# A whole decoder layer (causal self-attention, clipped cross-attention with layer norm, ternary/int8 FFN) written as a hand-synchronised five-engine pipeline over 16 token tiles

A Trainium2 kernel in raw Bass, reviewed for correctness before it was run.

## The reference

~~~python
import numpy as np
import jax
import jax.numpy as jnp
def _softmax(x, axis=-1):
    return jax.nn.softmax(x, axis=axis)
def _gelu(x):
    return jax.nn.gelu(x, approximate=True)
def _silu(x):
    return jax.nn.silu(x)
def _sigmoid(x):
    return jax.nn.sigmoid(x)
def _layernorm(x, axis=-1, eps=1e-05):
    m = jnp.mean(x, axis=axis, keepdims=True)
    v = jnp.var(x, axis=axis, keepdims=True)
    return (x - m) / jnp.sqrt(v + eps)
def _scatter_add(tgt, idx, src, axis=0):
    return tgt.at[idx].add(src)
def _segment_sum(src, seg, n):
    return jax.ops.segment_sum(src, seg, n)
kernel_name = 'mk_decoder_preln_d1_seqx_r8_d8efdd'
def setup_inputs(seed: int=0):
    np.random.seed(seed)
    _w = jnp.asarray
    def _rec_inputs():
        import jax
        import jax.numpy as jnp
        _rk = jax.random.key(seed)
        x = -0.0003929 + 0.9999 * jax.random.normal(jax.random.fold_in(_rk, 1), (32, 64, 256), jnp.float32)
        _lenS = 64 - jax.random.randint(jax.random.fold_in(_rk, 7), (32,), 0, max(1, 64 // 4) + 1, jnp.int32)
        _lenS2 = 64 - jax.random.randint(jax.random.fold_in(_rk, 8), (32,), 0, max(1, 64 // 4) + 1, jnp.int32)
        _ctx_2048P = jax.random.normal(jax.random.fold_in(_rk, 11), (32, 16, 256), jnp.float32)
        _ctx_2048c = jax.random.dirichlet(jax.random.fold_in(_rk, 511), 0.3 * jnp.ones((16,), jnp.float32), (32, 64))
        _ctx_2048t = jnp.einsum('bsk,bkd->bsd', _ctx_2048c, _ctx_2048P)
        _ctx_2048t = _ctx_2048t * jax.lax.rsqrt(jnp.mean(jnp.square(_ctx_2048t)) + 1e-12) * 0.953939
        ctx_2048 = -0.000514642 + 1.00011 * (_ctx_2048t + 0.3 * jax.random.normal(jax.random.fold_in(_rk, 611), (32, 64, 256), jnp.float32))
        _validS = jnp.arange(64)[None, :] < _lenS[:, None]
        _validS2 = jnp.arange(64)[None, :] < _lenS2[:, None]
        _causal = jnp.tril(jnp.ones((64, 64), dtype=bool))
        mask_BxS2_ik0 = jnp.where(jnp.broadcast_to(_validS2[:, :], (32, 64)), 0, 1).astype(jnp.int32)
        return (x, ctx_2048, mask_BxS2_ik0)
    x, ctx_2048, mask_BxS2_ik0 = _rec_inputs()
    def _L0_attn_setup():
        import jax, jax.numpy as jnp
        import numpy as np
        EMBED_DIM = 256
        NUM_HEADS = 16
        HEAD_DIM = EMBED_DIM // NUM_HEADS
        B, T = (2, 256)
        key = jax.random.key(seed)
        ks = jax.random.split(key, 5)
        s = 1.0 / np.sqrt(EMBED_DIM)
        return {'x': jax.random.normal(ks[0], (B, T, EMBED_DIM), dtype=jnp.float32), 'Wq': jax.random.uniform(ks[1], (EMBED_DIM, EMBED_DIM), jnp.float32, -s, s), 'Wk': jax.random.uniform(ks[2], (EMBED_DIM, EMBED_DIM), jnp.float32, -s, s), 'Wv': jax.random.uniform(ks[3], (EMBED_DIM, EMBED_DIM), jnp.float32, -s, s), 'Wo': jax.random.uniform(ks[4], (EMBED_DIM, EMBED_DIM), jnp.float32, -s, s)}
    _L0_attn_all = _L0_attn_setup()
    _L0_attn_in = {k: v for k, v in _L0_attn_all.items() if k in ('Wq', 'Wk', 'Wv', 'Wo')}
    del _L0_attn_all
    def _L0_xattn_setup():
        import jax, jax.numpy as jnp
        import numpy as np
        import math
        H = 256
        NH = 16
        HD = H // NH
        EPS_LN = 1e-05
        RES_SCALE_MAX = 0.3
        def _nan_clean(x, lim=10000.0):
            return jnp.nan_to_num(x, nan=0.0, posinf=lim, neginf=-lim)
        key = jax.random.key(seed)
        ks = jax.random.split(key, 12)
        B, S, T = (4, 256, 32)
        std = 1.0 / math.sqrt(H)
        return {'hidden_states': jax.random.normal(ks[0], (B, S, H), jnp.float32), 'audio_tokens': jax.random.normal(ks[1], (B, T, H), jnp.float32), 'attention_mask': jax.random.randint(ks[2], (B, T), 0, 2, jnp.int32), 'Wq': jax.random.normal(ks[3], (H, H), jnp.float32) * std, 'bq': jnp.zeros((H,), jnp.float32), 'Wk': jax.random.normal(ks[4], (H, H), jnp.float32) * std, 'bk': jnp.zeros((H,), jnp.float32), 'Wv': jax.random.normal(ks[5], (H, H), jnp.float32) * std, 'bv': jnp.zeros((H,), jnp.float32), 'Wo': jax.random.normal(ks[6], (H, H), jnp.float32) * std, 'bo': jnp.zeros((H,), jnp.float32), 'ln_gamma': jnp.ones((H,), jnp.float32), 'ln_beta': jnp.zeros((H,), jnp.float32), 'residual_scale': jnp.float32(0.05)}
    _L0_xattn_all = _L0_xattn_setup()
    _L0_xattn_in = {k: v for k, v in _L0_xattn_all.items() if k in ('Wq', 'bq', 'Wk', 'bk', 'Wv', 'bv', 'Wo', 'bo', 'ln_gamma', 'ln_beta', 'residual_scale')}
    del _L0_xattn_all
    def _L0_ffn_setup():
        import jax, jax.numpy as jnp
        import numpy as np
        EPS = 1e-05
        def _quant_weight(w):
            scale = jnp.clip(jnp.mean(jnp.abs(w)), EPS, None)
            wq = jnp.clip(jnp.round(w / scale), -1.0, 1.0) * scale
            return w + jax.lax.stop_gradient(wq - w)
        def _quant_act(x):
            scale = 127.0 / jnp.clip(jnp.max(jnp.abs(x), axis=-1, keepdims=True), EPS, None)
            xq = jnp.clip(jnp.round(x * scale), -128.0, 127.0) / scale
            return x + jax.lax.stop_gradient(xq - x)
        def bitlinear(x, w):
            return jnp.einsum('btc,oc->bto', _quant_act(x), _quant_weight(w))
        key = jax.random.key(seed)
        k1, k2, k3 = jax.random.split(key, 3)
        B, T, C, F = (2, 512, 256, 1024)
        x = jax.random.normal(k1, (B, T, C), dtype=jnp.float32)
        w_gate_up = jax.random.normal(k2, (2 * F, C), dtype=jnp.float32) * 0.02
        w_down = jax.random.normal(k3, (C, F), dtype=jnp.float32) * 0.02
        return {'x': x, 'w_gate_up': w_gate_up, 'w_down': w_down}
    _L0_ffn_all = _L0_ffn_setup()
    _L0_ffn_in = {k: v for k, v in _L0_ffn_all.items() if k in ('w_gate_up', 'w_down')}
    del _L0_ffn_all
    return {'x': x, 'ctx_2048': ctx_2048, 'mask_BxS2_ik0': mask_BxS2_ik0, 'L0_attn_Wq': _L0_attn_in['Wq'], 'L0_attn_Wk': _L0_attn_in['Wk'], 'L0_attn_Wv': _L0_attn_in['Wv'], 'L0_attn_Wo': _L0_attn_in['Wo'], 'L0_xattn_Wq': _L0_xattn_in['Wq'], 'L0_xattn_bq': _L0_xattn_in['bq'], 'L0_xattn_Wk': _L0_xattn_in['Wk'], 'L0_xattn_bk': _L0_xattn_in['bk'], 'L0_xattn_Wv': _L0_xattn_in['Wv'], 'L0_xattn_bv': _L0_xattn_in['bv'], 'L0_xattn_Wo': _L0_xattn_in['Wo'], 'L0_xattn_bo': _L0_xattn_in['bo'], 'L0_xattn_ln_gamma': _L0_xattn_in['ln_gamma'], 'L0_xattn_ln_beta': _L0_xattn_in['ln_beta'], 'L0_xattn_residual_scale': _L0_xattn_in['residual_scale'], 'L0_ffn_w_gate_up': _L0_ffn_in['w_gate_up'], 'L0_ffn_w_down': _L0_ffn_in['w_down']}
def reference(x, ctx_2048, mask_BxS2_ik0, L0_attn_Wq, L0_attn_Wk, L0_attn_Wv, L0_attn_Wo, L0_xattn_Wq, L0_xattn_bq, L0_xattn_Wk, L0_xattn_bk, L0_xattn_Wv, L0_xattn_bv, L0_xattn_Wo, L0_xattn_bo, L0_xattn_ln_gamma, L0_xattn_ln_beta, L0_xattn_residual_scale, L0_ffn_w_gate_up, L0_ffn_w_down):
    import jax
    import jax.numpy as jnp
    def _L0_attn_ref(x, Wq, Wk, Wv, Wo):
        import jax, jax.numpy as jnp
        import numpy as np
        EMBED_DIM = 256
        NUM_HEADS = 16
        HEAD_DIM = EMBED_DIM // NUM_HEADS
        B, T = (2, 256)
        Bsz, Tlen, C = x.shape
        H, D = (NUM_HEADS, HEAD_DIM)
        def proj(W):
            return (x @ W.T).reshape(Bsz, Tlen, H, D).transpose(0, 2, 1, 3)
        q, k, v = (proj(Wq), proj(Wk), proj(Wv))
        att = jnp.einsum('bhqd,bhkd->bhqk', q, k) / jnp.sqrt(jnp.float32(D))
        causal = jnp.tril(jnp.ones((Tlen, Tlen), dtype=bool))
        att = jnp.where(causal, att, -jnp.inf)
        att = jax.nn.softmax(att, axis=-1)
        out = jnp.einsum('bhqk,bhkd->bhqd', att, v)
        out = out.transpose(0, 2, 1, 3).reshape(Bsz, Tlen, C)
        return out @ Wo.T
    def _L0_xattn_ref(hidden_states, audio_tokens, attention_mask, Wq, bq, Wk, bk, Wv, bv, Wo, bo, ln_gamma, ln_beta, residual_scale):
        import jax, jax.numpy as jnp
        import numpy as np
        import math
        H = 256
        NH = 16
        HD = H // NH
        EPS_LN = 1e-05
        RES_SCALE_MAX = 0.3
        def _nan_clean(x, lim=10000.0):
            return jnp.nan_to_num(x, nan=0.0, posinf=lim, neginf=-lim)
        B, S, _ = hidden_states.shape
        T = audio_tokens.shape[1]
        hs = _nan_clean(hidden_states).astype(jnp.float32)
        at = _nan_clean(audio_tokens).astype(jnp.float32)
        def proj(x, W, b, L):
            y = x @ W.T + b
            return y.reshape(B, L, NH, HD).transpose(0, 2, 1, 3)
        q = _nan_clean(proj(hs, Wq, bq, S))
        k = _nan_clean(proj(at, Wk, bk, T))
        v = _nan_clean(proj(at, Wv, bv, T))
        scale = max(math.sqrt(HD), 1e-08)
        scores = jnp.einsum('bhsd,bhtd->bhst', q, k) / scale
        scores = jnp.clip(scores, -50.0, 50.0)
        scores = jnp.nan_to_num(scores, nan=0.0, posinf=50.0, neginf=-50.0)
        attend = (attention_mask.astype(jnp.float32) > 0.5)[:, None, None, :]
        scores = jnp.where(attend, scores, -10000.0)
        scores = jnp.clip(scores, -50.0, 50.0)
        probs = jax.nn.softmax(scores, axis=-1)
        probs = jnp.nan_to_num(probs, nan=0.0, posinf=1.0, neginf=0.0)
        probs = probs / (probs.sum(axis=-1, keepdims=True) + 1e-08)
        ctx = jnp.einsum('bhst,bhtd->bhsd', probs, v)
        ctx = ctx.transpose(0, 2, 1, 3).reshape(B, S, H)
        delta = _nan_clean(ctx @ Wo.T + bo)
        rs = jnp.clip(residual_scale, 0.0, RES_SCALE_MAX)
        delta = rs * delta
        mu = delta.mean(axis=-1, keepdims=True)
        var = jnp.mean((delta - mu) ** 2, axis=-1, keepdims=True)
        delta = (delta - mu) / jnp.sqrt(var + EPS_LN) * ln_gamma + ln_beta
        return delta
    def _L0_ffn_ref(x, w_gate_up, w_down):
        import jax, jax.numpy as jnp
        import numpy as np
        EPS = 1e-05
        def _quant_weight(w):
            scale = jnp.clip(jnp.mean(jnp.abs(w)), EPS, None)
            wq = jnp.clip(jnp.round(w / scale), -1.0, 1.0) * scale
            return w + jax.lax.stop_gradient(wq - w)
        def _quant_act(x):
            scale = 127.0 / jnp.clip(jnp.max(jnp.abs(x), axis=-1, keepdims=True), EPS, None)
            xq = jnp.clip(jnp.round(x * scale), -128.0, 127.0) / scale
            return x + jax.lax.stop_gradient(xq - x)
        def bitlinear(x, w):
            return jnp.einsum('btc,oc->bto', _quant_act(x), _quant_weight(w))
        h = bitlinear(x, w_gate_up)
        a, b = jnp.split(h, 2, axis=-1)
        h = jax.nn.silu(a) * b
        return bitlinear(h, w_down)
    x = x + _L0_attn_ref(_layernorm(x, axis=-1), L0_attn_Wq, L0_attn_Wk, L0_attn_Wv, L0_attn_Wo)
    x = x + _L0_xattn_ref(_layernorm(x, axis=-1), ctx_2048, mask_BxS2_ik0, L0_xattn_Wq, L0_xattn_bq, L0_xattn_Wk, L0_xattn_bk, L0_xattn_Wv, L0_xattn_bv, L0_xattn_Wo, L0_xattn_bo, L0_xattn_ln_gamma, L0_xattn_ln_beta, L0_xattn_residual_scale)
    x = x + _L0_ffn_ref(_layernorm(x, axis=-1), L0_ffn_w_gate_up, L0_ffn_w_down)
    return x
_drawn_inputs = setup_inputs
def setup_inputs(seed=0):
    import zlib
    import numpy as np
    out = dict(_drawn_inputs(seed))
    spreads = {'L0_xattn_bq': (0.0, 0.1),
     'L0_xattn_bk': (0.0, 0.8),
     'L0_xattn_bv': (0.0, 0.1),
     'L0_xattn_bo': (0.0, 0.1),
     'L0_xattn_ln_gamma': (1.0, 0.2),
     'L0_xattn_ln_beta': (0.0, 0.1)}
    factors = {'L0_attn_Wq': 2.888, 'L0_attn_Wk': 2.791, 'L0_ffn_w_gate_up': 8.0, 'L0_ffn_w_down': 7.782}
    for name, (base, spread) in spreads.items():
        noise = np.random.default_rng([zlib.crc32(name.encode()), seed]).standard_normal(out[name].shape)
        drawn = base * np.exp(spread * noise) if base else spread * noise
        out[name] = jnp.asarray(drawn.astype(out[name].dtype))
    for name, factor in factors.items():
        out[name] = (out[name] * factor).astype(out[name].dtype)
    return out
~~~

## The kernel

A first version; none has passed the check yet.

The kernel runs the full layer on tiles of 128 tokens. Four pipeline stages are in flight at once: input norm for tile i+3, self-attention for i+2, cross-attention for i+1 and the FFN for i. Heads are handled in pairs through block-diagonal K and V. Self-attention gets its row maxima from a first score pass and adds them, split into bf16 high and low parts, together with the causal mask through one extra matmul. FFN activations and weights become exact small integers in bf16, and their scales are applied after the matmuls. All eight PSUM banks are reused by hand, and one counting semaphore per event orders the engines.

~~~python
from contextlib import ExitStack
import numpy as np
import concourse.bass as bass
from concourse import mybir
F32 = mybir.dt.float32
BF16 = mybir.dt.bfloat16
I32 = mybir.dt.int32
ALU = mybir.AluOpType
ACT = mybir.ActivationFunctionType
AX = mybir.AxisListType
P = 128
B, S, C = 32, 64, 256
NT = B * S // P
NB = P // S
CC = C // P
H, D = 16, 16
NP = H // 2
PC = NP // CC
VW = 2 * D + 2
F = 1024
FC = F // P
HALF = F // 2
BANK = 512
SCALE = 1.0 / float(np.sqrt(D))
CLIP = 50.0 / SCALE
BIG = 1e30
EPS = 1e-5
ROUND = 1.5 * 2.0 ** 23
QMAX = 127.0
RS_MAX = 0.3
def decoder_layer(nc, xs, ctxT, mask, wq1, wk1, wv1, wo1, wq2, wk2, wv2, wo2, bq, bk, bv, bo, gamma, beta, rscale,
                  wgu, wdn, out):
    ctx = ExitStack()
    with ctx:
        def sb(name, shape, dt=F32):
            return ctx.enter_context(nc.sbuf_tensor(name, shape, dt))
        def sem(name):
            return ctx.enter_context(nc.semaphore(name))
        w_sb = {n: sb(n, [P, CC, C]) for n in ("wq1", "wk1", "wv1", "wo1", "wq2", "wk2", "wv2", "wo2")}
        wgu_f = sb("wgu_f", [P, CC, 2 * F])
        wdn_f = sb("wdn_f", [P, FC, C])
        wgu_q = sb("wgu_q", [P, CC, 2 * F], BF16)
        wdn_q = sb("wdn_q", [P, FC, C], BF16)
        bq_sb, bk_sb, bkm = sb("bq_sb", [P, CC]), sb("bk_sb", [P, CC]), sb("bkm", [P, CC, 2])
        bv_sb, bo_sb, bors = sb("bv_sb", [P, C]), sb("bo_sb", [P, C]), sb("bors", [P, C])
        gamma_sb, beta_sb = sb("gamma_sb", [P, C]), sb("beta_sb", [P, C])
        rs_in, rs_sb = sb("rs_in", [P, 1]), sb("rs_sb", [P, 1])
        mask_sb, hi_all, hi_cur = sb("mask_sb", [P, B], I32), sb("hi_all", [P, B]), sb("hi_cur", [P, NB])
        ident, identb = sb("ident", [P, P]), sb("identb", [P, P], BF16)
        ones = sb("ones", [P, P])
        head = sb("head", [P, 2])
        causal_q = sb("causal_q", [P, 2 * P], BF16)
        shift_l = sb("shift_l", [P, NP, 2, S], BF16)
        shift_r = sb("shift_r", [P, NB, S], BF16)
        nhalf, roundc = sb("nhalf", [P, 1]), sb("roundc", [P, 1])
        wabs, wscale, wrecip = sb("wabs", [P, 2]), sb("wscale", [P, 2]), sb("wrecip", [P, 2])
        xin, xres, xnA = sb("xin", [P, C]), sb("xres", [P, C]), sb("xnA", [P, C])
        x1, x1b, xnB = sb("x1", [P, C]), sb("x1b", [P, C]), sb("xnB", [P, C])
        x2, x2c, xnC, xrC = sb("x2", [P, C]), sb("x2c", [P, C]), sb("xnC", [P, C]), sb("xrC", [P, C])
        xqC = sb("xqC", [P, C], BF16)
        stats = {s: sb("stats" + s, [P, 6]) for s in "ABCD"}
        mv = {s: sb("mv" + s, [P, 2]) for s in "ABCD"}
        veps = {s: sb("veps" + s, [P, 1]) for s in "ABCD"}
        rstd = {s: sb("rstd" + s, [P, 1]) for s in "ABCD"}
        xnTA, xnTB, ctx_sb = sb("xnTA", [P, CC, P]), sb("xnTB", [P, CC, P]), sb("ctx_sb", [P, CC, P])
        xqT = sb("xqT", [P, CC, P], BF16)
        qT = {s: sb("qT" + s, [P, CC, NB, S]) for s in "AB"}
        kbd = {s: sb("kbd" + s, [P, CC, NB, 2, S]) for s in "AB"}
        vbd = {s: sb("vbd" + s, [P, NB, NP, VW]) for s in "AB"}
        negmax = sb("negmax", [P, H])
        nm_cat = sb("nm_cat", [P, 64], BF16)
        sclip = sb("sclip", [P, NP, NB, S])
        prob = {s: sb("prob" + s, [P, NP, NB, S]) for s in "AB"}
        dsum = sb("dsum", [P, NP, 2])
        rsum = {s: sb("rsum" + s, [P, NP, 2]) for s in "AB"}
        on = {s: sb("on" + s, [P, NP, 2, D]) for s in "AB"}
        oT = {s: sb("oT" + s, [P, CC, P]) for s in "AB"}
        yD, uD = sb("yD", [P, C]), sb("uD", [P, C])
        amax, xmul, sx, sx2 = sb("amax", [P, 2]), sb("xmul", [P, 1]), sb("sx", [P, 2]), sb("sx2", [P, 3])
        th, hh, hr = sb("th", [P, F]), sb("hh", [P, F]), sb("hr", [P, F])
        hmax, hsc = sb("hmax", [P, 2]), sb("hsc", [P, 4])
        hq = sb("hq", [P, F], BF16)
        hT = sb("hT", [P, FC, P], BF16)
        fin = sb("fin", [P, C])
        psum = ctx.enter_context(nc.psum_tensor("psum", [P, 8 * BANK], F32))
        def bank(n, width=BANK):
            return psum[:, n * BANK:n * BANK + width]
        def bank16(n, width):
            return psum[:, n * BANK:(n + 1) * BANK].bitcast(BF16)[:, 0:width]
        def four_banks(n):
            return psum[:, n * BANK:(n + PC) * BANK].rearrange("p (r w) -> p r w", r=PC)[:, :, 0:CC * P]
        s_w = {n: sem("loaded_" + n) for n in ("wk2", "wv2", "wq1", "wk1", "wv1", "wo1", "wq2", "wo2", "wgu", "wdn")}
        s_small = sem("small_inputs_loaded")
        s_chain = sem("setup_chain_dve")
        s_pchain = sem("setup_chain_pool")
        s_const = sem("constants_built")
        s_par = sem("parameters_ready")
        s_wsum = sem("weight_sums_ready")
        s_wtot = sem("weight_totals_ready")
        s_wquant = sem("weights_quantised")
        s_wscale = sem("weight_scales_ready")
        names = """x_loaded ctx_loaded xres_copied hi_copied x1b_ready x2_copied out_stored
            statsA statsB statsC statsD mvA mvB mvC mvD vepsA vepsB vepsC vepsD rstdA rstdB rstdC rstdD
            xnA_ready xnB_ready xnC_ready xn_t_A xn_t_B xq_t xnT_A_ready xnT_B_ready xqT_ready
            k2_done v2_done k2_ready v2_ready qk1_done qk1_ready v1_done v1_ready q2_done q2_ready
            smax_done negmax_ready nmhi_ready nm_ready nm_t shift_ready stA_done stB_done clip_done expA_done expB_done
            pvA_done pvB_done dsum_ready rsumA_ready rsumB_ready onA_ready onB_ready o_t_A o_t_B oTA_ready oTB_ready
            yA_done yB_done x1_ready yD_ready uD_ready x2_ready amax_ready xclip_ready sx_ready sx2_ready sx3_ready xr_ready xq_ready
            up0_done up1_done tanh0_done tanh1_done u0_done u1_done h0_done h1_done habs_done hs1_done hs2_done hs3_done
            hs4_done xk_ready hd_ready hr_done hq_done h_t hT_ready down_done fin_ready""".split()
        sems = {n: sem(n) for n in names}
        class Tiles:
            def __init__(self, eng, base):
                self.base = base
                self.kept = {} if isinstance(base, int) else {n: eng.to_reg(base + n) for n in range(1, L + 2)}
            def count(self, tile_offset):
                if isinstance(self.base, int):
                    n = min(self.base + tile_offset + 1, NT)
                    return n if n > 0 else None
                return self.kept.get(tile_offset + 1, self.base)
        def need(eng, tiles, name, tile_offset):
            n = tiles.count(tile_offset)
            if n is not None:
                eng.wait_ge(sems[name], n)
        def settled(eng):
            eng.wait_ge(s_const, 1)
        L, A, BB, CT = 3, 2, 1, 0
        def live(base, stage):
            return True if not isinstance(base, int) else 0 <= base + stage < NT
        def is_first(base, stage):
            return isinstance(base, int) and base + stage == 0
        def rounds(eng, body, before_ffn=None):
            for i in range(-3, 0):
                body(i, Tiles(eng, i))
            if before_ffn:
                before_ffn()
            with eng.Fori(0, NT - 3) as i:
                body(i, Tiles(eng, i))
            for i in range(NT - 3, NT):
                body(i, Tiles(eng, i))
        block = ctx.enter_context(nc.Block())
        @block.sync
        def _(sp):
            sp.dma_start(xin[:], xs[0]).then_inc(sems["x_loaded"], 16)
            for n, src in (("wq1", wq1), ("wk1", wk1), ("wv1", wv1)):
                sp.dma_start(w_sb[n][:], src).then_inc(s_w[n], 16)
            sp.dma_start(ctx_sb[:], ctxT[0]).then_inc(sems["ctx_loaded"], 16)
            for n, src in (("wo1", wo1), ("wk2", wk2), ("wv2", wv2), ("wq2", wq2), ("wo2", wo2)):
                sp.dma_start(w_sb[n][:], src).then_inc(s_w[n], 16)
            def body(i, t):
                if live(i, L) and not is_first(i, L):
                    need(sp, t, "xnA_ready", L - 1)
                    need(sp, t, "xres_copied", L - 1)
                    sp.dma_start(xin[:], xs[i + L]).then_inc(sems["x_loaded"], 16)
                if live(i, BB + 1) and not is_first(i, BB + 1):
                    need(sp, t, "v2_done", BB)
                    sp.dma_start(ctx_sb[:], ctxT[i + BB + 1]).then_inc(sems["ctx_loaded"], 16)
                if live(i, CT):
                    need(sp, t, "fin_ready", CT)
                    sp.dma_start(out[i + CT], fin[:]).then_inc(sems["out_stored"], 16)
            rounds(sp, body)
            sp.wait_ge(sems["out_stored"], 16 * NT)
        @block.gpsimd
        def _(pool):
            done = [0]
            def step(ins):
                done[0] += 1
                ins.then_inc(s_pchain, 1)
                pool.wait_ge(s_pchain, done[0])
            for z in (ident, identb, causal_q, shift_l, shift_r, nm_cat):
                pool.memset(z[:], 0.0).then_inc(s_pchain, 1)
                done[0] += 1
            for s in "AB":
                pool.memset(vbd[s][:], 0.0).then_inc(s_pchain, 1)
                done[0] += 1
            pool.memset(ones[:], 1.0).then_inc(s_pchain, 1)
            pool.memset(nhalf[:], -0.5).then_inc(s_pchain, 1)
            pool.memset(roundc[:], ROUND).then_inc(s_pchain, 1)
            done[0] += 3
            pool.wait_ge(s_pchain, done[0])
            for m in (ident, identb):
                step(pool.affine_select(out=m[:], in_=m[:], compare_op=ALU.not_equal, fill=1.0, base=0,
                                        pattern=[[-1, P]], channel_multiplier=1))
            for b in range(NB):
                v = causal_q[b * S:(b + 1) * S, :].rearrange("q (h k) -> q h k", k=S)
                step(pool.affine_select(out=v, in_=v, compare_op=ALU.is_ge, fill=-BIG, base=0,
                                        pattern=[[0, 2 * P // S], [-1, S]], channel_multiplier=1))
            for r in (0, 32):
                v = shift_l[r:r + H, :, :, :]
                step(pool.affine_select(out=v, in_=v, compare_op=ALU.not_equal, fill=1.0, base=0,
                                        pattern=[[-2, CC], [-2 * CC, PC], [-1, 2], [0, S]], channel_multiplier=1))
            v = shift_l[64:64 + S, :, :, :]
            step(pool.affine_select(out=v, in_=v, compare_op=ALU.is_ge, fill=-BIG, base=0,
                                    pattern=[[0, NP], [0, 2], [-1, S]], channel_multiplier=1))
            v = shift_r[64:64 + S, :, :]
            step(pool.affine_select(out=v, in_=v, compare_op=ALU.not_equal, fill=1.0, base=0,
                                    pattern=[[0, NB], [-1, S]], channel_multiplier=1))
            for s in "AB":
                pool.memset(vbd[s][0:S, :, :, 2 * D:2 * D + 1], 1.0).then_inc(s_pchain, 1)
                pool.memset(vbd[s][S:P, :, :, 2 * D + 1:2 * D + 2], 1.0).then_inc(s_pchain, 1)
                done[0] += 2
            pool.wait_ge(s_pchain, done[0])
            pool.memset(hi_cur[:], 0.0).then_inc(s_const, 1)
            pool.wait_ge(s_const, 1)
            def rsqrt(t, s, stage):
                settled(pool)
                need(pool, t, "mv" + s, stage)
                pool.tensor_scalar(veps[s][:], mv[s][:, 1:2], EPS, None, ALU.add).then_inc(sems["veps" + s], 1)
                need(pool, t, "veps" + s, stage)
                pool.tensor_tensor(rstd[s][:], veps[s][:], nhalf[:], ALU.pow).then_inc(sems["rstd" + s], 1)
            def body(i, t):
                if live(i, BB):
                    rsqrt(t, "B", BB)
                if live(i, CT):
                    rsqrt(t, "C", CT)
                    settled(pool)
                    need(pool, t, "fin_ready", CT - 1)
                    need(pool, t, "x2_ready", CT)
                    pool.tensor_copy(x2c[:], x2[:]).then_inc(sems["x2_copied"], 1)
                if live(i, BB):
                    if is_first(i, BB):
                        pool.wait_ge(s_par, 1)
                    need(pool, t, "x1_ready", BB)
                    need(pool, t, "x2_ready", BB - 1)
                    pool.tensor_tensor(x1b[:], x1[:], beta_sb[:], ALU.add).then_inc(sems["x1b_ready"], 1)
                    settled(pool)
                    need(pool, t, "clip_done", BB - 1)
                    pool.tensor_copy(hi_cur[:], hi_all[:, bass.ds((i + BB) * NB, NB)]).then_inc(sems["hi_copied"], 1)
                if live(i, L):
                    rsqrt(t, "A", L)
                if live(i, BB):
                    rsqrt(t, "D", BB)
                if live(i, L):
                    settled(pool)
                    need(pool, t, "xnA_ready", L)
                    need(pool, t, "x1_ready", L - 1)
                    pool.tensor_copy(xres[:], xin[:]).then_inc(sems["xres_copied"], 1)
            rounds(pool, body)
        @block.scalar
        def _(act):
            for dst, src in ((bq_sb, bq), (bk_sb, bk), (bv_sb, bv), (bo_sb, bo), (gamma_sb, gamma), (beta_sb, beta),
                             (rs_in, rscale), (mask_sb, mask)):
                act.dma_start(dst[:], src).then_inc(s_small, 16)
            act.dma_start(wgu_f[:], wgu).then_inc(s_w["wgu"], 16)
            act.dma_start(wdn_f[:], wdn).then_inc(s_w["wdn"], 16)
            act.wait_ge(s_const, 1)
            act.wait_ge(s_par, 1)
            def body(i, t):
                if live(i, A):
                    need(act, t, "xn_t_A", A)
                    need(act, t, "v1_done", A - 1)
                    act.activation(xnTA[:], bank(2, C).rearrange("p (c t) -> p c t", c=CC), ACT.Copy)\
                       .then_inc(sems["xnT_A_ready"], 1)
                if live(i, BB):
                    need(act, t, "k2_done", BB)
                    need(act, t, "stB_done", BB - 1)
                    for h in range(2):
                        for c in range(CC):
                            last = act.activation(kbd["B"][:, c, :, h, :],
                                                  bank(6)[:, c * P:(c + 1) * P].rearrange("p (b k) -> p b k", b=NB),
                                                  ACT.Identity, bias=bkm[:, c, h:h + 1], scale=head[:, h:h + 1])
                    last.then_inc(sems["k2_ready"], 1)
                if live(i, A):
                    need(act, t, "qk1_done", A)
                    need(act, t, "stA_done", A - 1)
                    act.activation(qT["A"][:], bank(3)[:, 0:C].rearrange("p (c b q) -> p c b q", c=CC, b=NB), ACT.Copy)
                    for h in range(2):
                        last = act.activation(kbd["A"][:, :, :, h, :],
                                              bank(3)[:, C:2 * C].rearrange("p (c b k) -> p c b k", c=CC, b=NB),
                                              ACT.Copy, scale=head[:, h:h + 1])
                    last.then_inc(sems["qk1_ready"], 1)
                if live(i, BB):
                    need(act, t, "xn_t_B", BB)
                    need(act, t, "q2_done", BB - 1)
                    act.activation(xnTB[:], bank(5, C).rearrange("p (c t) -> p c t", c=CC), ACT.Copy)\
                       .then_inc(sems["xnT_B_ready"], 1)
                    need(act, t, "q2_done", BB)
                    need(act, t, "stB_done", BB - 1)
                    for c in range(CC):
                        last = act.activation(qT["B"][:, c, :, :],
                                              bank(6)[:, c * P:(c + 1) * P].rearrange("p (b q) -> p b q", b=NB),
                                              ACT.Identity, bias=bq_sb[:, c:c + 1])
                    last.then_inc(sems["q2_ready"], 1)
                if live(i, CT):
                    need(act, t, "xq_t", CT)
                    need(act, t, "up1_done", CT - 1)
                    act.activation(xqT[:], bank16(4, C).rearrange("p (c t) -> p c t", c=CC), ACT.Copy)\
                       .then_inc(sems["xqT_ready"], 1)
                if live(i, BB):
                    need(act, t, "clip_done", BB)
                    need(act, t, "pvB_done", BB - 1)
                    act.activation(prob["B"][:, 0:PC], sclip[:, 0:PC], ACT.Exp, scale=SCALE)
                    act.activation(prob["B"][:, PC:NP], sclip[:, PC:NP], ACT.Exp, scale=SCALE)\
                       .then_inc(sems["expB_done"], 1)
                if live(i, A):
                    need(act, t, "stA_done", A)
                    need(act, t, "pvA_done", A - 1)
                    for c in range(CC):
                        last = act.activation(prob["A"][:, c * PC:(c + 1) * PC].rearrange("p r b q -> p r (b q)"),
                                              four_banks(0)[:, :, c * P:(c + 1) * P], ACT.Exp, scale=SCALE)
                    last.then_inc(sems["expA_done"], 1)
                if live(i, CT):
                    need(act, t, "up0_done", CT)
                    need(act, t, "sx2_ready", CT)
                    need(act, t, "u0_done", CT - 1)
                    act.activation(th[:, 0:HALF], bank(4), ACT.Tanh, scale=sx2[:, 0:1]).then_inc(sems["tanh0_done"], 1)
                    need(act, t, "up1_done", CT)
                    need(act, t, "u1_done", CT - 1)
                    act.activation(th[:, HALF:F], bank(6), ACT.Tanh, scale=sx2[:, 0:1]).then_inc(sems["tanh1_done"], 1)
                if live(i, BB):
                    need(act, t, "o_t_B", BB)
                    need(act, t, "yB_done", BB - 1)
                    act.activation(oT["B"][:], bank(2, C).rearrange("p (c t) -> p c t", c=CC), ACT.Copy)\
                       .then_inc(sems["oTB_ready"], 1)
                if live(i, CT):
                    need(act, t, "h1_done", CT)
                    need(act, t, "hs4_done", CT)
                    need(act, t, "hq_done", CT - 1)
                    act.activation(hr[:], hh[:], ACT.Identity, bias=roundc[:], scale=hsc[:, 2:3])\
                       .then_inc(sems["hr_done"], 1)
                if live(i, A):
                    need(act, t, "o_t_A", A)
                    need(act, t, "yA_done", A - 1)
                    act.activation(oT["A"][:], bank(0, C).rearrange("p (c t) -> p c t", c=CC), ACT.Copy)\
                       .then_inc(sems["oTA_ready"], 1)
                if live(i, CT):
                    need(act, t, "h_t", CT)
                    need(act, t, "down_done", CT - 1)
                    act.activation(hT[:], bank16(4, F).rearrange("p (c t) -> p c t", c=FC), ACT.Copy)\
                       .then_inc(sems["hT_ready"], 1)
            rounds(act, body)
        @block.tensor
        def _(pe):
            def project(dst, x, w, n0, n1):
                for c in range(CC):
                    last = pe.matmul(dst, x[:, c, :], w[:, c, n0:n1], start=(c == 0), stop=(c == CC - 1))
                return last
            def project_t(dst, x, w):
                for o in range(CC):
                    for c in range(CC):
                        last = pe.matmul(dst[:, o * P:(o + 1) * P], w[:, c, o * P:(o + 1) * P], x[:, c, :],
                                         start=(c == 0), stop=(c == CC - 1))
                return last
            def transposes(dst, src, n, idt):
                for c in range(n):
                    last = pe.transpose(dst[:, c * P:(c + 1) * P], src[:, c * P:(c + 1) * P], idt[:])
                return last
            def scores_t(s, bank0, shift):
                for n in range(NP):
                    c, r = n // PC, 32 * (n % PC)
                    dst = bank(bank0 + n % PC)[:, c * P:(c + 1) * P]
                    if shift:
                        pe.matmul(dst, shift_l[:, n, :, :], shift_r[:, :, :], start=True, stop=False,
                                  skip_group_check=True)
                    for b in range(NB):
                        last = pe.matmul(dst[:, b * S:(b + 1) * S], kbd[s][r:r + 32, c, b, :, :],
                                         qT[s][r:r + 32, c, b, :], start=not shift, stop=True,
                                         skip_group_check=True, tile_position=(r, 0))
                return last
            def values(s, dst):
                for n in range(NP):
                    for b in range(NB):
                        last = pe.matmul(dst[b * S:(b + 1) * S, n * VW:(n + 1) * VW], prob[s][:, n, b, :],
                                         vbd[s][:, b, n, :], start=True, stop=True, skip_group_check=True)
                return last
            pe.wait_ge(s_const, 1)
            def body(i, t):
                if live(i, BB):
                    pe.wait_ge(sems["ctx_loaded"], 16 * (i + BB + 1))
                    if is_first(i, BB):
                        pe.wait_ge(s_w["wk2"], 16)
                        pe.wait_ge(s_w["wv2"], 16)
                    need(pe, t, "h1_done", CT - 1)
                    project_t(bank(6), ctx_sb, w_sb["wk2"]).then_inc(sems["k2_done"], 1)
                    project(bank(7, C), ctx_sb, w_sb["wv2"], 0, C).then_inc(sems["v2_done"], 1)
                if live(i, A):
                    need(pe, t, "xnA_ready", A)
                    need(pe, t, "oTB_ready", BB - 1)
                    transposes(bank(2), xnA, CC, ident).then_inc(sems["xn_t_A"], 1)
                    need(pe, t, "xnT_A_ready", A)
                    need(pe, t, "yD_ready", BB - 1)
                    if is_first(i, A):
                        pe.wait_ge(s_w["wq1"], 16)
                        pe.wait_ge(s_w["wk1"], 16)
                        pe.wait_ge(s_w["wv1"], 16)
                    project_t(bank(3)[:, 0:C], xnTA, w_sb["wq1"])
                    project_t(bank(3)[:, C:2 * C], xnTA, w_sb["wk1"]).then_inc(sems["qk1_done"], 1)
                    need(pe, t, "hT_ready", CT - 1)
                    project(bank(4, C), xnTA, w_sb["wv1"], 0, C).then_inc(sems["v1_done"], 1)
                if live(i, BB):
                    need(pe, t, "xnB_ready", BB)
                    need(pe, t, "fin_ready", CT - 1)
                    transposes(bank(5), xnB, CC, ident).then_inc(sems["xn_t_B"], 1)
                if live(i, A):
                    need(pe, t, "qk1_ready", A)
                    need(pe, t, "oTA_ready", A - 1)
                    need(pe, t, "x1_ready", A - 1)
                    for n in range(PC):
                        pe.matmul(bank(n, CC * P), identb[:], causal_q[:], start=True, stop=False,
                                  skip_group_check=True)
                    for c in range(CC):
                        for n in range(PC):
                            r = 32 * n
                            for b in range(NB):
                                last = pe.matmul(bank(n)[b * S:(b + 1) * S, c * P:(c + 1) * P],
                                                 qT["A"][r:r + 32, c, b, :], kbd["A"][r:r + 32, c, b, :, :],
                                                 start=False, stop=True, skip_group_check=True,
                                                 tile_position=(r, b * S))
                    last.then_inc(sems["smax_done"], 1)
                if live(i, BB):
                    need(pe, t, "xnT_B_ready", BB)
                    need(pe, t, "k2_ready", BB)
                    if is_first(i, BB):
                        pe.wait_ge(s_w["wq2"], 16)
                    project_t(bank(6), xnTB, w_sb["wq2"]).then_inc(sems["q2_done"], 1)
                if live(i, CT):
                    need(pe, t, "xq_ready", CT)
                    need(pe, t, "v1_ready", A)
                    transposes(bank16(4, C), xqC, CC, identb).then_inc(sems["xq_t"], 1)
                if live(i, BB):
                    need(pe, t, "q2_ready", BB)
                    need(pe, t, "v2_ready", BB)
                    need(pe, t, "v1_ready", A)
                    need(pe, t, "xqT_ready", CT)
                    scores_t("B", 4, False).then_inc(sems["stB_done"], 1)
                if live(i, A):
                    settled(pe)
                    need(pe, t, "nm_ready", A)
                    pe.transpose(bank16(0, P)[0:64, :], nm_cat[:], identb[:]).then_inc(sems["nm_t"], 1)
                    need(pe, t, "shift_ready", A)
                    scores_t("A", 0, True).then_inc(sems["stA_done"], 1)
                if live(i, CT):
                    if is_first(i, CT):
                        pe.wait_ge(s_wquant, 1)
                    need(pe, t, "xqT_ready", CT)
                    need(pe, t, "clip_done", BB)
                    for g in range(2):
                        for n, f0 in ((4 + 2 * g, g * HALF), (5 + 2 * g, F + g * HALF)):
                            for c in range(CC):
                                last = pe.matmul(bank(n), xqT[:, c, :], wgu_q[:, c, f0:f0 + HALF],
                                                 start=(c == 0), stop=(c == CC - 1))
                        last.then_inc(sems[f"up{g}_done"], 1)
                if live(i, BB):
                    need(pe, t, "expB_done", BB)
                    need(pe, t, "v2_ready", BB)
                    need(pe, t, "expA_done", A)
                    values("B", bank(0)).then_inc(sems["pvB_done"], 1)
                if live(i, A):
                    need(pe, t, "expA_done", A)
                    need(pe, t, "v1_ready", A)
                    values("A", bank(1)).then_inc(sems["pvA_done"], 1)
                if live(i, BB):
                    need(pe, t, "onB_ready", BB)
                    transposes(bank(2), on["B"][:].rearrange("p n h d -> p (n h d)"), CC, ident)\
                        .then_inc(sems["o_t_B"], 1)
                    if is_first(i, BB):
                        pe.wait_ge(s_w["wo2"], 16)
                    need(pe, t, "oTB_ready", BB)
                    project(bank(3, C), oT["B"], w_sb["wo2"], 0, C).then_inc(sems["yB_done"], 1)
                if live(i, A):
                    need(pe, t, "onA_ready", A)
                    need(pe, t, "onB_ready", BB)
                    transposes(bank(0), on["A"][:].rearrange("p n h d -> p (n h d)"), CC, ident)\
                        .then_inc(sems["o_t_A"], 1)
                if live(i, CT):
                    need(pe, t, "hq_done", CT)
                    transposes(bank16(4, F), hq, FC, identb).then_inc(sems["h_t"], 1)
                if live(i, A):
                    if is_first(i, A):
                        pe.wait_ge(s_w["wo1"], 16)
                    need(pe, t, "oTA_ready", A)
                    project(bank(1, C), oT["A"], w_sb["wo1"], 0, C).then_inc(sems["yA_done"], 1)
                if live(i, CT):
                    need(pe, t, "hT_ready", CT)
                    for c in range(FC):
                        last = pe.matmul(bank(5, C), hT[:, c, :], wdn_q[:, c, :], start=(c == 0), stop=(c == FC - 1))
                    last.then_inc(sems["down_done"], 1)
            def weight_totals():
                pe.wait_ge(s_wsum, 2)
                pe.matmul(bank(0)[:, 0:2], ones[:], wabs[:], start=True, stop=True).then_inc(s_wtot, 1)
                pe.wait_ge(s_wscale, 1)
                pe.wait_ge(s_wquant, 1)
            rounds(pe, body, weight_totals)
        @block.vector
        def _(dve):
            done = [0]
            def step(ins):
                done[0] += 1
                ins.then_inc(s_chain, 1)
                dve.wait_ge(s_chain, done[0])
            def stats_of(t, s, stage, x):
                dve.bn_stats(stats[s][:], x[:]).then_inc(sems["stats" + s], 1)
                settled(dve)
                need(dve, t, "stats" + s, stage)
                dve.bn_aggr(mv[s][:], stats[s][:]).then_inc(sems["mv" + s], 1)
            def normalise(t, s, stage, xn, x, name):
                need(dve, t, "mv" + s, stage)
                need(dve, t, "rstd" + s, stage)
                dve.tensor_scalar(xn[:], x[:], mv[s][:, 0:1], rstd[s][:], ALU.subtract, ALU.mult)\
                   .then_inc(sems[name], 1)
            def spread_values(s, src, bias, name):
                for b in range(NB):
                    for h in range(2):
                        o = vbd[s][h * S:(h + 1) * S, b, :, h * D:(h + 1) * D]
                        v = src[b * S:(b + 1) * S, :].rearrange("p (n h d) -> p n h d", n=NP, h=2)[:, :, h, :]
                        if bias is None:
                            last = dve.tensor_copy(o, v)
                        else:
                            bb = bias[b * S:(b + 1) * S, :].rearrange("p (n h d) -> p n h d", n=NP, h=2)[:, :, h, :]
                            last = dve.tensor_tensor(o, v, bb, ALU.add)
                last.then_inc(sems[name], 1)
            def mix(t, s, stage, n, eps):
                o = bank(n, NP * VW).rearrange("p (n w) -> p n w", w=VW)
                need(dve, t, f"pv{s}_done", stage)
                if eps:
                    dve.tensor_scalar(dsum[:], o[:, :, 2 * D:VW], 1.0 + eps, None, ALU.mult)\
                       .then_inc(sems["dsum_ready"], 1)
                    need(dve, t, "dsum_ready", stage)
                    dve.reciprocal(rsum[s][:], dsum[:]).then_inc(sems[f"rsum{s}_ready"], 1)
                else:
                    dve.reciprocal(rsum[s][:], o[:, :, 2 * D:VW]).then_inc(sems[f"rsum{s}_ready"], 1)
                need(dve, t, f"rsum{s}_ready", stage)
                need(dve, t, f"o_t_{s}", stage - 1)
                dve.tensor_tensor(on[s][:], o[:, :, 0:2 * D].rearrange("p n (h d) -> p n h d", h=2),
                                  rsum[s][:].unsqueeze(3).broadcast_to([P, NP, 2, D]), ALU.mult)\
                   .then_inc(sems[f"on{s}_ready"], 1)
            def first_norm(t, i):
                dve.wait_ge(sems["x_loaded"], 16 * (i + L + 1))
                stats_of(t, "A", L, xin)
                need(dve, t, "xn_t_A", L - 1)
                normalise(t, "A", L, xnA, xin, "xnA_ready")
            def gate(t, g, bank_a, bank_b):
                h = hh[:, g * HALF:(g + 1) * HALF]
                need(dve, t, f"tanh{g}_done", CT)
                need(dve, t, "hr_done", CT - 1)
                dve.scalar_tensor_tensor(h, th[:, g * HALF:(g + 1) * HALF], 1.0, bank(bank_a), ALU.add, ALU.mult)\
                   .then_inc(sems[f"u{g}_done"], 1)
                need(dve, t, f"u{g}_done", CT)
                dve.tensor_tensor(h, h, bank(bank_b), ALU.mult).then_inc(sems[f"h{g}_done"], 1)
            def body(i, t):
                if live(i, BB):
                    need(dve, t, "x1_ready", BB)
                    stats_of(t, "B", BB, x1)
                    need(dve, t, "v2_done", BB)
                    need(dve, t, "pvB_done", BB - 1)
                    spread_values("B", bank(7, C), bv_sb, "v2_ready")
                if live(i, CT):
                    need(dve, t, "x2_ready", CT)
                    stats_of(t, "C", CT, x2)
                if live(i, BB):
                    need(dve, t, "xn_t_B", BB - 1)
                    normalise(t, "B", BB, xnB, x1, "xnB_ready")
                if live(i, A):
                    need(dve, t, "v1_done", A)
                    need(dve, t, "pvA_done", A - 1)
                    spread_values("A", bank(4, C), None, "v1_ready")
                if live(i, CT):
                    normalise(t, "C", CT, xnC, x2, "xnC_ready")
                    need(dve, t, "xnC_ready", CT)
                    dve.tensor_reduce(amax[:, 0:1], xnC[:], AX.X, ALU.max, apply_absolute_value=True)\
                       .then_inc(sems["amax_ready"], 1)
                    need(dve, t, "amax_ready", CT)
                    dve.tensor_scalar(amax[:, 1:2], amax[:, 0:1], EPS, None, ALU.max).then_inc(sems["xclip_ready"], 1)
                    need(dve, t, "xclip_ready", CT)
                    dve.reciprocal(xmul[:], amax[:, 1:2]).then_inc(sems["sx_ready"], 1)
                    dve.tensor_scalar(sx[:, 0:1], amax[:, 1:2], wscale[:, 0:1], 1.0 / QMAX, ALU.mult, ALU.mult)\
                       .then_inc(sems["sx3_ready"], 1)
                    need(dve, t, "sx_ready", CT)
                    dve.tensor_scalar(sx[:, 1:2], xmul[:], QMAX, None, ALU.mult).then_inc(sems["habs_done"], 1)
                    need(dve, t, "sx3_ready", CT)
                    dve.tensor_scalar(sx2[:, 0:1], sx[:, 0:1], 0.5, None, ALU.mult).then_inc(sems["sx2_ready"], 1)
                    need(dve, t, "habs_done", CT)
                    dve.tensor_scalar(xrC[:], xnC[:], sx[:, 1:2], ROUND, ALU.mult, ALU.add)\
                       .then_inc(sems["xr_ready"], 1)
                    need(dve, t, "xr_ready", CT)
                    need(dve, t, "xq_t", CT - 1)
                    dve.tensor_scalar(xqC[:], xrC[:], ROUND, QMAX, ALU.subtract, ALU.min).then_inc(sems["xq_ready"], 1)
                if live(i, A):
                    need(dve, t, "smax_done", A)
                    dve.tensor_reduce(negmax[:].rearrange("p (r m) -> p r m", r=PC),
                                      four_banks(0).rearrange("p r (m k) -> p r m k", k=S), AX.X, ALU.max,
                                      negate=True).then_inc(sems["negmax_ready"], 1)
                    need(dve, t, "negmax_ready", A)
                    need(dve, t, "nm_t", A - 1)
                    dve.tensor_copy(nm_cat[:, 0:H], negmax[:]).then_inc(sems["nmhi_ready"], 1)
                    need(dve, t, "nmhi_ready", A)
                    dve.tensor_tensor(nm_cat[:, 32:32 + H], negmax[:], nm_cat[:, 0:H], ALU.subtract)\
                       .then_inc(sems["nm_ready"], 1)
                    need(dve, t, "nm_t", A)
                    need(dve, t, "stA_done", A - 1)
                    dve.tensor_copy(shift_r[0:64, :, :],
                                    bank16(0, P)[0:64, :].rearrange("p (b q) -> p b q", b=NB))\
                       .then_inc(sems["shift_ready"], 1)
                if live(i, BB):
                    need(dve, t, "stB_done", BB)
                    need(dve, t, "hi_copied", BB)
                    need(dve, t, "expB_done", BB - 1)
                    st = four_banks(4).rearrange("p r (c b q) -> p r c b q", c=CC, b=NB)
                    to = sclip[:].rearrange("p (c r) b q -> p r c b q", c=CC)
                    for b in range(NB):
                        last = dve.tensor_scalar(to[:, :, :, b, :], st[:, :, :, b, :], -CLIP, hi_cur[:, b:b + 1],
                                                 ALU.max, ALU.min)
                    last.then_inc(sems["clip_done"], 1)
                if live(i, CT):
                    gate(t, 0, 4, 5)
                if live(i, L):
                    first_norm(t, i)
                if live(i, CT):
                    gate(t, 1, 6, 7)
                if live(i, BB):
                    mix(t, "B", BB, 0, 1e-8)
                if live(i, A):
                    mix(t, "A", A, 1, 0.0)
                if live(i, CT):
                    need(dve, t, "h0_done", CT)
                    need(dve, t, "h1_done", CT)
                    dve.tensor_scalar(hsc[:, 0:1], sx[:, 0:1], sx2[:, 0:1], None, ALU.mult)\
                       .then_inc(sems["xk_ready"], 1)
                    dve.tensor_reduce(hmax[:, 0:1], hh[:], AX.X, ALU.max, apply_absolute_value=True)\
                       .then_inc(sems["hs1_done"], 1)
                    need(dve, t, "xk_ready", CT)
                    need(dve, t, "hs1_done", CT)
                    dve.tensor_scalar(hmax[:, 1:2], hmax[:, 0:1], hsc[:, 0:1], EPS, ALU.mult, ALU.max)\
                       .then_inc(sems["hs2_done"], 1)
                    need(dve, t, "hs2_done", CT)
                    dve.reciprocal(hsc[:, 1:2], hmax[:, 1:2]).then_inc(sems["hs3_done"], 1)
                    dve.tensor_scalar(hsc[:, 3:4], hmax[:, 1:2], wscale[:, 1:2], 1.0 / QMAX, ALU.mult, ALU.mult)\
                       .then_inc(sems["hd_ready"], 1)
                    need(dve, t, "hs3_done", CT)
                    dve.tensor_scalar(hsc[:, 2:3], hsc[:, 1:2], hsc[:, 0:1], QMAX, ALU.mult, ALU.mult)\
                       .then_inc(sems["hs4_done"], 1)
                    need(dve, t, "hr_done", CT)
                    need(dve, t, "h_t", CT - 1)
                    dve.tensor_scalar(hq[:], hr[:], ROUND, QMAX, ALU.subtract, ALU.min).then_inc(sems["hq_done"], 1)
                if live(i, BB):
                    need(dve, t, "yB_done", BB)
                    dve.scalar_tensor_tensor(yD[:], bank(3, C), rs_sb[:], bors[:], ALU.mult, ALU.add)\
                       .then_inc(sems["yD_ready"], 1)
                    need(dve, t, "yD_ready", BB)
                    stats_of(t, "D", BB, yD)
                    need(dve, t, "mvD", BB)
                    dve.scalar_tensor_tensor(uD[:], yD[:], mv["D"][:, 0:1], gamma_sb[:], ALU.subtract, ALU.mult)\
                       .then_inc(sems["uD_ready"], 1)
                    need(dve, t, "uD_ready", BB)
                    need(dve, t, "rstdD", BB)
                    need(dve, t, "x1b_ready", BB)
                    need(dve, t, "x2_copied", BB - 1)
                    dve.scalar_tensor_tensor(x2[:], uD[:], rstd["D"][:], x1b[:], ALU.mult, ALU.add)\
                       .then_inc(sems["x2_ready"], 1)
                if live(i, A):
                    need(dve, t, "yA_done", A)
                    need(dve, t, "xres_copied", A)
                    need(dve, t, "x1b_ready", A - 1)
                    dve.tensor_tensor(x1[:], bank(1, C), xres[:], ALU.add).then_inc(sems["x1_ready"], 1)
                if live(i, CT):
                    need(dve, t, "down_done", CT)
                    need(dve, t, "hd_ready", CT)
                    need(dve, t, "x2_copied", CT)
                    if not is_first(i, CT):
                        dve.wait_ge(sems["out_stored"], 16 * (i + CT))
                    dve.scalar_tensor_tensor(fin[:], bank(5, C), hsc[:, 3:4], x2c[:], ALU.mult, ALU.add)\
                       .then_inc(sems["fin_ready"], 1)
            dve.wait_ge(s_const, 1)
            dve.wait_ge(s_small, 16 * 8)
            for h in range(2):
                step(dve.tensor_reduce(head[:, h:h + 1],
                                       ident[:].rearrange("p (a h c) -> p a h c", h=2, c=D)[:, :, h, :], AX.XY, ALU.add))
            for c in range(CC):
                step(dve.tensor_scalar(bkm[:, c, :], head[:], bk_sb[:, c:c + 1], None, ALU.mult))
            step(dve.tensor_scalar(rs_sb[:], rs_in[:], 0.0, RS_MAX, ALU.max, ALU.min))
            step(dve.tensor_scalar(bors[:], bo_sb[:], rs_sb[:], None, ALU.mult))
            step(dve.tensor_scalar(hi_all[:], mask_sb[:], 0.5, 2 * CLIP, ALU.is_gt, ALU.mult))
            dve.tensor_scalar(hi_all[:], hi_all[:], CLIP, None, ALU.subtract).then_inc(s_par, 1)
            dve.wait_ge(s_par, 1)
            def quantise_weights():
                for n, (w, name) in enumerate(((wgu_f, "wgu"), (wdn_f, "wdn"))):
                    dve.wait_ge(s_w[name], 16)
                    dve.tensor_reduce(wabs[:, n:n + 1], w[:], AX.XY, ALU.add, apply_absolute_value=True)\
                       .then_inc(s_wsum, 1)
                dve.wait_ge(s_wtot, 1)
                for n, size in enumerate((2 * F * C, F * C)):
                    last = dve.tensor_scalar(wscale[:, n:n + 1], bank(0)[:, n:n + 1], 1.0 / size, EPS,
                                             ALU.mult, ALU.max)
                last.then_inc(s_wscale, 1)
                dve.wait_ge(s_wscale, 1)
                step(dve.reciprocal(wrecip[:], wscale[:]))
                for n, (w, q) in enumerate(((wgu_f, wgu_q), (wdn_f, wdn_q))):
                    step(dve.tensor_scalar(w[:], w[:], wrecip[:, n:n + 1], 1.0, ALU.mult, ALU.min))
                    step(dve.tensor_scalar(w[:], w[:], -1.0, ROUND, ALU.max, ALU.add))
                    step(dve.tensor_scalar(q[:], w[:], ROUND, None, ALU.subtract))
                dve.memset(wabs[:], 0.0).then_inc(s_wquant, 1)
            rounds(dve, body, quantise_weights)
    return nc
def kernel(**inputs):
    import numpy as _np
    import concourse.bacc as _bacc
    from concourse import mybir as _mybir
    from concourse.bass_utils import run_bass_kernel_spmd as _run
    x = {n: _np.asarray(a) for n, a in inputs.items()}
    def rows(a):
        return a.reshape(NT, P, C)
    def turned(w):
        return w.T.reshape(w.shape[1] // P, P, w.shape[0]).transpose(1, 0, 2)
    def column(b):
        return b.reshape(CC, P).T
    def spread(b, n):
        return _np.broadcast_to(b.reshape(1, n), (P, n))
    mask_t = x["mask_BxS2_ik0"].T
    arrays = {
        "xs": rows(x["x"]),
        "ctxT": rows(x["ctx_2048"]).reshape(NT, P, CC, P).transpose(0, 3, 2, 1),
        "mask": _np.concatenate([mask_t, mask_t], axis=0),
        "wq1": turned(x["L0_attn_Wq"]), "wk1": turned(x["L0_attn_Wk"]),
        "wv1": turned(x["L0_attn_Wv"]), "wo1": turned(x["L0_attn_Wo"]),
        "wq2": turned(x["L0_xattn_Wq"]), "wk2": turned(x["L0_xattn_Wk"]),
        "wv2": turned(x["L0_xattn_Wv"]), "wo2": turned(x["L0_xattn_Wo"]),
        "bq": column(x["L0_xattn_bq"]), "bk": column(x["L0_xattn_bk"]),
        "bv": spread(x["L0_xattn_bv"], C), "bo": spread(x["L0_xattn_bo"], C),
        "gamma": spread(x["L0_xattn_ln_gamma"], C), "beta": spread(x["L0_xattn_ln_beta"], C),
        "rscale": spread(x["L0_xattn_residual_scale"], 1),
        "wgu": turned(x["L0_ffn_w_gate_up"]), "wdn": turned(x["L0_ffn_w_down"]),
    }
    nc = _bacc.Bacc("TRN2", target_bir_lowering=False, num_devices=1)
    feeds, args = {}, []
    for name, a in arrays.items():
        a = _np.ascontiguousarray(a)
        feeds[f"in_{name}"] = a
        args.append(nc.dram_tensor(f"in_{name}", a.shape, _mybir.dt.from_np(a.dtype), kind="ExternalInput").ap())
    args.append(nc.dram_tensor("out_0", (NT, P, C), _mybir.dt.float32, kind="ExternalOutput").ap())
    decoder_layer(nc, *args)
    r = _run(nc, [feeds], core_ids=[0])
    return r.results[0]["out_0"].reshape(B, S, C)
~~~

## The check

The check is the build for the chip, then a run in the instruction-level simulator with its race detector on. The run must end, and the outputs must be finite and agree with the reference within bounds. The ways it can end:

A. it passes
B. a data race: two accesses to the same memory (SBUF, PSUM or DRAM) that nothing orders, a PSUM bank conflict among them
C. a semaphore race: a wait that different increments can meet, or an increment or clear that is not ordered with a wait and can change what the wait sees
D. deadlock or hang: instructions wait on each other for ever, whether the build finds the cycle, the simulator stops, or the run times out
E. NaN or inf turns up in an output or on the way
F. wrong values: finite, but they differ from the reference by more than the check allows
G. a read of memory that was never written or still holds another tile's data, or an access out of bounds
H. the build refuses the kernel: no space, an operand or instruction that the hardware rules do not allow, or a check of the builder such as low-precision accumulation
I. the chip stops the program with an error

## The review, before the run

**PSUM banks, traced per trip.**
- Bank 0: smax, `negmax`, `nm_t`, shift copy, scores A, Exp, `pvB`, mix B, `o_t_A`, `oTA`. Each handover has a wait: `nm_ready`, `shift_ready`, `expA_done`, `onB_ready`, then `oTA_ready` at A-1.
- Bank 1 closes through `x1_ready`, bank 2 through `oTB_ready` at BB-1, and bank 3 through `yD_ready` at BB-1.
- Bank 4: v1, `xq_t`, scores B, up0, `h_t`. The waits are `v1_ready`, `xqT_ready`, `clip_done`, `hq_done` and `hT_ready`.
- Banks 5 to 7 close through `fin_ready` and `h1_done`.
- ACT and DVE never read one bank together. `gate` reads banks 4 and 6 only after `tanh0_done` or `tanh1_done`.

**Pipeline edges.**
- At i=15 the BB block with its `fin_ready` wait is skipped, yet up0 writes bank 5. `xqT_ready` for tile 15 descends from DVE's `xq_ready`, issued after tile 14's `fin`, so the order holds.
- At i=-1 PE does not wait on `clip_done` directly. `expB_done` implies it before trip 0 reuses banks 4 to 7.
- `weight_totals` uses bank 0 after PE has waited on `oTA_ready` and `onB_ready`. PE then waits on `s_wscale` before smax.

**Counts.** NT=16, so the loop covers i=0..12, with three trips before and three after. Every per-tile semaphore rises once per tile. `min(..., NT)` caps the epilogue waits at 16, and offset -1 falls back to `base`, which is 0 on the first loop trip. `is_first(i, CT)` can never be true inside the loop, but `weight_totals` already waits on `s_wquant`.

**DMA semaphores.** `x_loaded`, `ctx_loaded` and `out_stored` each have one transfer in flight. `s_small` is awaited only at its full 128.

**Deadlock.** The tightest loop is DVE waiting on `nm_t` while PE must first issue scores B. Scores B need `q2_ready`, `v2_ready`, `v1_ready` and `xqT_ready`, all produced earlier in DVE and ACT order. The pool's late `rsqrt` D and `xres` copy wait only on DVE work that does not need them first.

**SBUF reuse.** `xnTA`, `kbd`, `qT`, `vbd`, `prob`, `sclip`, `nm_cat`, `shift_r`, `hq`, `hT`, `x1b`, `x2c` and `fin` each have a wait on the previous tile's reader. DVE reads `sx2` in the `hsc` step without its own wait, but `tanh0_done` covers it. Same-engine read-after-write carries explicit waits.

**Accumulation.** Trainium skill, "PSUM — Partial Sum Buffer": a starting matmul clears the written-bits of the whole bank in the quadrants it touches. Groups sharing a bank run one after another. The causal and shift matmuls start before the accumulating ones. Row tile r=32n always writes its own bank, so row tiles never meet in one.

**Layout.** `negmax` index 4r+2c+h matches the `shift_l` pattern `[[-2, CC], [-2*CC, PC], [-1, 2], ...]`. The mask is duplicated over the two heads. Channel order n·32+h·16+d matches Wo.

**Numerics.** CLIP=200 raw is 50 scaled. A fully masked row gives exp(-50)≈2e-22, a sum near 1e-20 and a finite reciprocal. `ROUND` gives round-to-even. The tanh form of SiLU folds both scales correctly. A weight at a ternary boundary might flip, but rarely.

**Uninitialised reads.** None found: constants, `nm_cat` and the zero blocks of `vbd` are filled before `s_const`.

**Space.** SBUF stays well below 208 KiB per partition. There are about 117 semaphores against 256 in hardware, some of which may be reserved.

**Least trusted.** Builder acceptance: the four-dimension `affine_select` pattern on a three-free-dimension view, partition-relative indexing at starts 32 and 64, fp32 32-row tiles with `tile_position=(r, b*S)`, and `values` writing partition 64 without a tile position. Next is the race detector's view of the `last` idiom, which relies on in-order completion.

A 0.56, B 0.10, C 0.04, D 0.04, E 0.02, F 0.08, G 0.02, H 0.13, I 0.01

Forecast: A.

## The result

The version passed the check.

## Why

The build accepted the kernel, and the simulator run ended with no race and values within bounds. No earlier try or reduced run is shown, so the reasons below come from the code. Every "would break" is not run.

**PSUM bank 4 has five users per trip.** They are v1, the `xqC` transposes, scores B, up0 and the `hq` transposes. Each overwrite waits for the last reader:
- `need(pe, t, "v1_ready", A)` comes before the `xqC` transposes.
- `need(pe, t, "xqT_ready", CT)` comes before scores B.
- `need(pe, t, "clip_done", BB)` comes before up0.
- `hq_done` comes before the `hq` transposes.
- `need(pe, t, "hT_ready", CT - 1)` comes before the next v1.

Without the `xqT_ready` wait ahead of `scores_t("B", 4, False)`, PE could overwrite the bank while ACT still copies it.

**Written-bits in self-attention.** Per the Trainium skill, "PSUM — Partial Sum Buffer", a starting matmul clears the bits of its whole bank in the quadrants written. In `scores_t` the pairs n and n+4 share a bank. Each shift matmul is followed at once by its two score matmuls with `start=not shift`, so n is finished before n+4 clears the bits. Hoisting all eight shift matmuls to the front would make the first four pairs overwrite their mask and shift. The first pass may start early because one causal matmul per bank covers both halves.

**Trips where a stage is missing.** Some waits sit inside a stage that is not live at the end.
- At i=14 the self-attention block is skipped, and with it `need(pe, t, "yD_ready", BB - 1)` for bank 3. The yB matmul is still ordered: it needs `oTB_ready` for tile 15, which follows `onB_ready`. DVE issues that after its own `need(dve, t, "yD_ready", BB)` of the previous trip.
- At i=15 the `fin_ready` wait for bank 5 is skipped. Here up0 needs `xqT_ready`, which comes from DVE's `xq_ready`, issued after `fin` of tile 14. This rests on DVE finishing in order.

**Counts.** Each per-tile semaphore that an engine instruction raises reaches 16; the three raised by DMAs reach 256. `n = min(self.base + tile_offset + 1, NT)` caps the epilogue waits. Without the cap, `need(pe, t, "v1_ready", A)` at i=14 would ask for 17 and hang. In the loop, offset -1 becomes the register itself, which is 0 on the first trip.

**Values.**
- `vbd` keeps its zeros and its two ones columns, because `spread_values` writes, in each head's rows, only that head's own D columns, all below column 2·D.
- The index 4r+2c+h of `negmax` equals the `shift_l` pattern.
- Rounding in the bf16 shift is common to all keys of a query, so the ones-column sum divides it out.
- FFN products are integers. The sums are at most 127·256 in the up matmul and 127·1024 in the down matmul, both below 2^24.

**Not settled.** The margin to the bounds is not printed. Nothing shows how many quantised values flip against the reference, or how the race detector models order within an engine.

## On a chip

The pass does not prove the places that rely on completion order within one engine, such as the `last` increments and `fin` before the next tile's `xq_ready`; that rests on the code. The rounding in `act.activation(hr[:], hh[:], ACT.Identity, bias=roundc[:], scale=hsc[:, 2:3])` also leans on Identity being exact near 1.5·2^23, where one unit in the last place is one quantisation step; the Trainium skill, "ScalarE: Activation LUTs", gives Identity a generation budget of 1 ULP. No chip run is shown.

## The review in hindsight

The forecast was right. What decided it was the walk through the eight banks with named waits that close them, together with the look at trips where a stage is absent. The review saw that at i=15 the `fin_ready` wait is skipped and found the order that replaces it.

That look was not carried through. "bank 3 through `yD_ready` at BB-1" quotes a wait that sits under `if live(i, A):` and is not executed at i=14, when cross-attention still writes bank 3. The order exists, through `oTB_ready`, `onB_ready` and DVE's own `yD_ready` wait, but the review did not show it.

The doubts it ranked first, builder acceptance of the `affine_select` patterns and of the tile positions, were closed by the run: the build took them.

## What to carry to other kernels

In a software pipeline with a prologue and an epilogue, list for each buffer the waits that stand inside a stage's condition, then redo the check for each trip where that stage is absent; another chain must order the overwrite there. Where accumulation groups share a PSUM bank, check that each group is finished before the next starting matmul in that bank, because that matmul clears the written-bits of the whole bank in its quadrants. Check that epilogue wait targets are capped at the number of increments that will ever arrive.
